# A change to a kernel

A Trainium2 kernel in raw Bass. Each change is traced through the code before it is run; then its result is given, and at the end why.

## The inputs

From the reference program:

~~~python
kernel_name = 'mk_prb_d1_jaxref_r2_e63069'
_drawn_inputs = setup_inputs
def setup_inputs(seed: int=0):
    np.random.seed(seed)
    _w = jnp.asarray
    def _L0_attn_setup():
        import jax, jax.numpy as jnp
        import numpy as np
        B, N, DM, H = (1, 1024, 512, 16)
        CURV = 1.0
        key = jax.random.key(seed)
        ks = jax.random.split(key, 5)
        s = 1.0 / np.sqrt(DM)
        x = jax.random.normal(ks[0], (B, N, DM), dtype=jnp.float32)
        Wq = jax.random.uniform(ks[1], (DM, DM), jnp.float32, -s, s)
        Wk = jax.random.uniform(ks[2], (DM, DM), jnp.float32, -s, s)
        Wv = jax.random.uniform(ks[3], (DM, DM), jnp.float32, -s, s)
        Wo = jax.random.uniform(ks[4], (DM, DM), jnp.float32, -s, s)
        return {'x': x, 'Wq': Wq, 'Wk': Wk, 'Wv': Wv, 'Wo': Wo}
    _L0_attn_in = _L0_attn_setup()
    def _L0_ffn_setup():
        import jax, jax.numpy as jnp
        import numpy as np
        INT4_QMAX = 7.0
        def simulate_quantize_int4(w):
            scale = jnp.max(jnp.abs(w)) / INT4_QMAX
            q = jnp.clip(jnp.round(w / scale), -8.0, 7.0)
            return q * scale
        key = jax.random.key(seed)
        k_x, k_w, k_bias, k_a, k_b = jax.random.split(key, 5)
        d_in, features, rank = (512, 512, 16)
        x = jax.random.normal(k_x, (4, 4096, d_in), dtype=jnp.float32)
        kernel = jax.random.normal(k_w, (d_in, features), dtype=jnp.float32)
        bias = jax.random.normal(k_bias, (features,), dtype=jnp.float32)
        a = jax.random.normal(k_a, (d_in, rank), dtype=jnp.float32) * (1.0 / np.sqrt(d_in))
        b = jax.random.normal(k_b, (rank, features), dtype=jnp.float32) * 0.01
        return {'x': x, 'kernel': kernel, 'bias': bias, 'a': a, 'b': b}
    _L0_ffn_in = _L0_ffn_setup()
    _d = {'L0_attn_x': _L0_attn_in['x'], 'L0_attn_Wq': _L0_attn_in['Wq'], 'L0_attn_Wk': _L0_attn_in['Wk'], 'L0_attn_Wv': _L0_attn_in['Wv'], 'L0_attn_Wo': _L0_attn_in['Wo'], 'L0_ffn_kernel': _L0_ffn_in['kernel'], 'L0_ffn_bias': _L0_ffn_in['bias'], 'L0_ffn_a': _L0_ffn_in['a'], 'L0_ffn_b': _L0_ffn_in['b']}
    _x0 = _d['L0_attn_x']
    _d['L0_attn_x'] = jax.random.normal(jax.random.fold_in(jax.random.key(seed), 1), (8, 1024, 512), dtype=_x0.dtype)
    del _x0
    return _d
def setup_inputs(seed=0):
    import zlib
    import numpy as np
    out = dict(_drawn_inputs(seed))
    spreads = {}
    factors = {'L0_attn_Wq': 8.0,
     'L0_attn_Wk': 8.0,
     'L0_attn_Wv': 8.0,
     'L0_attn_Wo': 8.0,
     'L0_ffn_a': 8.0,
     'L0_ffn_b': 8.0}
    for name, (base, spread) in spreads.items():
        noise = np.random.default_rng([zlib.crc32(name.encode()), seed]).standard_normal(out[name].shape)
        drawn = base * np.exp(spread * noise) if base else spread * noise
        out[name] = jnp.asarray(drawn.astype(out[name].dtype))
    for name, factor in factors.items():
        out[name] = (out[name] * factor).astype(out[name].dtype)
    return out
~~~

## The kernel

This version passes the check below. Parts that the changes do not touch are left out, as marked.

~~~python
import concourse.bass as bass
from concourse import mybir
from contextlib import ExitStack
F32, F16, I32 = mybir.dt.float32, mybir.dt.float16, mybir.dt.int32
ALU = mybir.AluOpType
ACT = mybir.ActivationFunctionType
AX = mybir.AxisListType
ds = bass.ds
B, N, DM, H = 8, 1024, 512, 16
HD = DM // H
P = 128
T = B * N
KC = DM // P
G4 = P // HD
NT = T // P
JC = N // P
HALF = 512
BLK = 512
TPB = BLK // P
NB = T // BLK
RANK = 16
EPS = 1e-5
ROUND = 1.5 * 2.0 ** 23
AUG = 8
ROWS = 3 * HD + AUG
RS = 64.0
CS = RS * RS / 2
NORM_MIN = 16.0
W_TOP = 16.0
LEAD = 3
RING = 5
IN_SLOTS = 56
LATE = 2
POOL_COLS = 1664
class Signals:
    def __init__(self, sem):
        self.sem, self.count = sem, 0
    def done(self, ins, by=1):
        ins.then_inc(self.sem, by)
        self.count += by
        return self.sem, self.count
def wait(engine, *tickets):
    for t in tickets:
        if t is not None:
            engine.wait_ge(*t)
def build(nc, x, wq_t, wk_t, wv_t, wo_t, ffn_w, bias, a_t, b, ident, out):
    ctx = ExitStack()
    with ctx:
        names = ("pe", "act", "dve", "pool", "load", "x", "stack0", "stack1", "feat", "v", "res",
                 "att", "z", "rz", "norm", "raw", "resin0", "resin1", "out0", "out1")
        sems = [ctx.enter_context(nc.semaphore("s_" + n)) for n in names]
        S = {n: Signals(s) for n, s in zip(names, sems)}
        PE, AC, DV, PL = (S[n] for n in ("pe", "act", "dve", "pool"))
        dma = {n: S[n] for n in names[4:]}
        def meet():
            for s in dma.values():
                if s.count:
                    nc.sync.wait_ge(s.sem, s.count)
            nc.all_engine_barrier()
            for s in S.values():
                if s.count:
                    nc.sync.sem_clear(s.sem)
                s.count = 0
            nc.all_engine_barrier()
        def load(name, dst, src):
            return S[name].done(nc.sync.dma_start(dst, src), 16)
        def on_dve(ins):
            t = DV.done(ins)
            wait(nc.vector, t)
            return t
        def scratch(name, shape, dt):
            return nc.dram_tensor(name, shape, dt).ap()
        feat_d = {k: scratch(f"{k}_d", [NB * DM, BLK], F16) for k in ("qh", "ql", "kh", "kl")}
        aug_d = {k: scratch(f"aug_{k}_d", [NB * P, BLK], F16) for k in "qk"}
        v_d = scratch("v_d", [T, DM], F32)
        res_d = scratch("res_d", [T, DM], F32)
        att_d = scratch("att_d", [NB * DM, BLK], F32)
        z_d = scratch("z_d", [NB * H, BLK], F32)
        rz_d = scratch("rz_d", [NB * H, BLK], F32)
        outer_sb = lambda name, shape, dt=F32: ctx.enter_context(nc.sbuf_tensor(name, shape, dt))
# ... lines 81 to 84 left out
        IQ, IK, IV, IO, IF, IVO = 5, 6, 7, 8, 9, 10
        env = dict(locals())
        fast(nc, env)
        r = DV.done(nc.vector.tensor_reduce(flag_all[:, 0:1], flag[:, :], AX.X, ALU.max))
        wait(nc.gpsimd, r)
        r = PL.done(nc.gpsimd.partition_all_reduce(flag_all[:, 1:2], flag_all[:, 0:1], P, bass.bass_isa.ReduceOp.max))
        wait(nc.vector, r)
        DV.done(nc.vector.tensor_copy(flag_int[:, :], flag_all[:, 1:2]))
        wait(nc.vector, (DV.sem, DV.count))
        meet()
        small_norm = nc.values_load(flag_int[0:1, 0:1], min_val=0, max_val=1)
        with nc.If(small_norm > 0):
            general(nc, env)
        nc.end_ifs()
def fast(nc, e):
    S, PE, AC, DV, PL = e["S"], e["PE"], e["AC"], e["DV"], e["PL"]
    meet, load, on_dve = e["meet"], e["load"], e["on_dve"]
    feat_d, aug_d, v_d, res_d, att_d, z_d, rz_d = (e[k] for k in ("feat_d", "aug_d", "v_d", "res_d", "att_d", "z_d", "rz_d"))
    x, out, scale, flag = e["x"], e["out"], e["scale"], e["flag"]
    IQ, IK, IV, IO, IF, IVO = (e[k] for k in ("IQ", "IK", "IV", "IO", "IF", "IVO"))
    with ExitStack() as ctx:
        def sb(name, shape, dt=F32):
            return ctx.enter_context(nc.sbuf_tensor(name, shape, dt))
        def ps(name, cols=HALF):
            return ctx.enter_context(nc.psum_tensor(name, [P, cols], F32))
        W = {k: (sb(f"W{k}h", [P, KC, DM], F16), sb(f"W{k}l", [P, KC, DM], F16)) for k in "qkvof"}
        bias_b, idn, idn16, ones = sb("bias_b", [P, DM]), sb("idn", [P, P]), sb("idn16", [P, P], F16), sb("ones", [P, HD])
        QS = [sb(f"QS{i}", [ROWS, G4, N], F16) for i in range(2)]
        KS = [sb(f"KS{i}", [ROWS, G4, N], F16) for i in range(2)]
        VS = [sb(f"VS{i}", [P, JC, P]) for i in range(2)]
        cosh = sb("cosh", [P, RING, G4 * HALF])
        root = sb("root", [P, 3, G4 * HALF])
        xt = sb("xt", [P, TPB, DM])
        xn = sb("xn", [P, 2, DM])
        xh, xl = sb("xh", [P, 2, KC, P], F16), sb("xl", [P, 2, KC, P], F16)
# ... lines 120 to 122 left out
        feat = {k: sb(f"feat_{k}", [P, KC, 2 * P], F16) for k in ("qh", "ql", "kh", "kl")}
        aug_o = sb("aug_o", [P, 2, 2 * P], F16)
        v_o, f_o = sb("v_o", [P, DM]), sb("f_o", [P, DM])
        stats, mv, ln = sb("stats", [P, TPB, 6]), sb("mv", [P, TPB, 2]), sb("ln", [P, 5, TPB])
        nrm, rcp = sb("nrm", [P, 2, H]), sb("rcp", [P, 3, 2, H])
        o_s, z_s = sb("o_s", [P, HALF]), sb("z_s", [P, HALF])
        raw, rzb = sb("raw", [P, KC, 2 * P]), sb("rzb", [P, KC, 2 * P])
# ... lines 130 to 132 left out
        pU = ps("pU", 4 * HALF)
        pO, pZ = ps("pO"), ps("pZ")
# ... lines 135 to 139 left out
        for k, src in zip("qkvof", (e["wq_t"], e["wk_t"], e["wv_t"], e["wo_t"], e["ffn_w"])):
# ... lines 141 to 188 left out
            def __init__(self):
                self.n, self.readers = 0, [[], []]
# ... lines 191 to 200 left out
                nc.tensor.matmul(bank[:, :], hi(c), wl, start=False, stop=False)
                last = nc.tensor.matmul(bank[:, :], lo(c), wh, start=False, stop=c == KC - 1)
            return PE.done(last)
        def projections(blk, misc):
            t = {}
            t["x"] = load("x", xt[:, :, :], x[ds(blk * BLK, BLK), :].rearrange("(i p) n -> p i n", p=P))
            def moments():
                wait(nc.vector, t["x"])
                for i in range(TPB):
                    r = DV.done(nc.vector.bn_stats(stats[:, i, :], xt[:, i, :]))
                wait(nc.vector, r)
                for i in range(TPB):
                    r = DV.done(nc.vector.bn_aggr(mv[:, i, :], stats[:, i, :]))
                wait(nc.vector, r)
                r = DV.done(nc.vector.tensor_scalar(ln[:, 0, :], mv[:, :, 1], EPS, None, ALU.add))
                wait(nc.scalar, r)
                t["std"] = AC.done(nc.scalar.activation(ln[:, 1, :], ln[:, 0, :], ACT.Sqrt))
            def inverse():
# ... lines 219 to 221 left out
                on_dve(nc.vector.tensor_tensor(ln[:, 4, :], ln[:, 3, :], ln[:, 0, :], ALU.mult))
                on_dve(nc.vector.tensor_scalar(ln[:, 3, :], ln[:, 4, :], -0.5, 1.5, ALU.mult, ALU.add))
                on_dve(nc.vector.tensor_tensor(ln[:, 1, :], ln[:, 2, :], ln[:, 3, :], ALU.mult))
                normalise(0)
                normalise(1)
            def normalise(i):
                wait(nc.vector, t.get(("T", i - 2)))
                t["xn", i] = DV.done(nc.vector.tensor_scalar(xn[:, i % 2, :], xt[:, i, :], mv[:, i, 0:1], ln[:, 1, i:i + 1],
                                                             ALU.subtract, ALU.mult))
                wait(nc.gpsimd, t["xn", i])
                t["xb", i] = PL.done(nc.gpsimd.tensor_tensor(xt[:, i, :], xt[:, i, :], bias_b[:, :], ALU.add))
            def transposes(i):
                def fill():
                    k = t["bank", "T", i] = misc.take()
                    wait(nc.tensor, t["xn", i])
                    for c in range(KC):
                        m = nc.tensor.transpose(pM[k][:, c * P:(c + 1) * P], xn[:, i % 2, c * P:(c + 1) * P], idn[:, :])
                    t["T", i] = PE.done(m)
                def empty():
                    k = t["bank", "T", i]
                    v = pM[k][:, :].rearrange("p (c n) -> p c n", c=KC)
                    wait(nc.vector, t["T", i], t.get(("F", i - 2)))
                    on_dve(nc.vector.tensor_copy(xh[:, i % 2, :, :], v))
                    t["xT", i] = DV.done(nc.vector.tensor_tensor(xl[:, i % 2, :, :], v, xh[:, i % 2, :, :], ALU.subtract))
                    misc.readers[k] = [t["xT", i]]
                    if i + 2 < TPB:
                        normalise(i + 2)
                return [(0, fill), (1, empty)]
            def unit(i, key):
                def fill():
                    k = t["bank", key, i] = misc.take()
                    wait(nc.tensor, t["xT", i])
                    t[key.upper(), i] = product(pM[k], lambda c: xh[:, i % 2, c, :], lambda c: xl[:, i % 2, c, :], W[key])
                return fill
            def qk_unit(i, s):
                key = "qk"[s]
                def empty():
                    k = t["bank", key, i]
                    wait(nc.scalar, t[key.upper(), i], t.get(("TX", s, i - 1)), t.get(("sum", s, i - 1)))
                    r = AC.done(nc.scalar.activation(qk[:, s, :], pM[k][:, :], ACT.Copy, scale=scale[:, IQ + s:IQ + s + 1]))
                    misc.readers[k] = [r]
                    wait(nc.scalar, r)
                    t["sq", s, i] = AC.done(nc.scalar.activation(sqr[:, s, :], qk[:, s, :], ACT.Square))
                def norm():
                    wait(nc.vector, t["sq", s, i], t.get(("augd", i - 1)))
                    t["sum", s, i] = DV.done(nc.vector.tensor_reduce(nrm[:, s, :], sqr[:, s, :].rearrange("p (h d) -> p h d", h=H), AX.X, ALU.add))
                    if s == 1:
                        features(i)
                return [(0, unit(i, key)), (1, empty), (3, norm)]
            def features(i):
                wait(nc.vector, t["sum", 1, i])
                fl = flag[:, :].rearrange("p (s h) -> p s h", s=2)
                DV.done(nc.vector.scalar_tensor_tensor(out=fl, in0=nrm[:, :, :], scalar=NORM_MIN, in1=fl, op0=ALU.is_lt, op1=ALU.max))
                on_dve(nc.vector.tensor_scalar(rcp[:, 0, :, :], nrm[:, :, :], NORM_MIN, 1.0, ALU.max, ALU.subtract))
                on_dve(nc.vector.reciprocal(rcp[:, 1, :, :], rcp[:, 0, :, :]))
                on_dve(nc.vector.tensor_tensor(rcp[:, 2, :, :], nrm[:, :, :], rcp[:, 1, :, :], ALU.mult))
                R, M = rcp[:, 1, :, :], rcp[:, 2, :, :]
                v = qk[:, :, :].rearrange("p s (h d) -> p s h d", h=H)
                for s, factor in ((0, -2.0 * RS), (1, RS)):
                    t["scaled", i] = DV.done(nc.vector.scalar_tensor_tensor(
                        out=v[:, s], in0=v[:, s], scalar=factor, in1=R[:, s, :].unsqueeze(2).to_broadcast([P, H, HD]),
                        op0=ALU.mult, op1=ALU.mult))
                wait(nc.vector, t.get(("AU", i - 1)))
                two = lambda a: a.unsqueeze(2).to_broadcast([P, H, 2])
                q, k = aug[:, 0, :, :], aug[:, 1, :, :]
                for dst, full in ((q[:, :, 0:2], M[:, 0, :]), (q[:, :, 3:5], R[:, 0, :]), (k[:, :, 0:3:2], R[:, 1, :]), (k[:, :, 3:6:2], M[:, 1, :])):
# ... lines 288 to 316 left out
                    wait(nc.tensor, t["scaled", i])
# ... lines 318 to 330 left out
            def aug_unit(i):
# ... lines 332 to 338 left out
                def empty():
# ... lines 340 to 344 left out
                    if i % 2:
                        cols = slice((i // 2) * 2 * P, (i // 2 + 1) * 2 * P)
                        wait(nc.sync, r, t["fl", 0, i], t["fl", 1, i])
                        for key, f in feat.items():
                            load("feat", feat_d[key][ds(blk * DM, DM), cols].rearrange("(g p) n -> p g n", p=P), f[:, :, :])
                        for s in range(2):
                            t["feat_stored"] = load("feat", aug_d["qk"[s]][ds(blk * P, P), cols], aug_o[:, s, :])
                return [(0, fill), (1, empty)]
            units = [[(0, moments), (3, inverse)], [], [], transposes(0), []]
            for i in range(TPB):
                units += [qk_unit(i, 0), qk_unit(i, 1), v_unit(i), f_unit(i)]
                units.append(transposes(i + 1) if i + 1 < TPB else [])
                units += [feature_unit(i, 0), feature_unit(i, 1), aug_unit(i)]
            return units
        def output(blk, misc):
            t = {}
            rows = ds(blk * H, H)
            flat = lambda d: d[rows, :].rearrange("r (q n) -> (r q) n", q=P // H)
            t["z"] = load("z", zc[:, 0, :], flat(z_d))
            def divisors():
                wait(nc.vector, t["z"])
                r = DV.done(nc.vector.reciprocal(zc[:, 1, :], zc[:, 0, :]))
                wait(nc.sync, r)
                t["rz"] = load("rz", flat(rz_d), zc[:, 1, :])
            def fetch(i):
                cols = slice(i * 2 * P, (i + 1) * 2 * P)
                wait(nc.sync, t["rz"], t.get(("a", i - 1)))
                load("raw", raw[:, :, :], att_d[ds(blk * DM, DM), cols].rearrange("(g p) n -> p g n", p=P))
                for h in range(G4):
                    src = rz_d[rows, cols].rearrange("(g h) n -> h g n", h=G4)[h:h + 1].to_broadcast([HD, KC, 2 * P])
                    t["raw", i] = load("raw", rzb[h * HD:(h + 1) * HD, :, :], src)
            def divide(i):
                wait(nc.vector, t["raw", i], t.get(("O", 2 * i - 1)))
                on_dve(nc.vector.tensor_tensor(raw[:, :, :], raw[:, :, :], rzb[:, :, :], ALU.mult))
                on_dve(nc.vector.tensor_copy(ah[:, :, :], raw[:, :, :]))
                t["a", i] = DV.done(nc.vector.tensor_tensor(al[:, :, :], raw[:, :, :], ah[:, :, :], ALU.subtract))
            def tile(i):
                cols = slice(i % 2 * P, (i % 2 + 1) * P)
                def fill():
                    k = t["bank", i] = misc.take()
                    wait(nc.sync, t.get(("stored", i - 2)))
                    t["res", i] = load(f"resin{i % 2}", res_i[:, i % 2, :], res_d[ds(blk * BLK + i * P, P), :])
                    wait(nc.tensor, t["a", i // 2])
                    t["O", i] = product(pM[k], lambda c: ah[:, c, cols], lambda c: al[:, c, cols], W["o"])
                def empty():
                    k = t["bank", i]
                    wait(nc.vector, t["O", i], t["res", i])
                    r = DV.done(nc.vector.scalar_tensor_tensor(out=res_i[:, i % 2, :], in0=pM[k][:, :], scalar=scale[:, IVO:IVO + 1],
                                                               in1=res_i[:, i % 2, :], op0=ALU.mult, op1=ALU.add))
                    misc.readers[k] = [r]
                    wait(nc.sync, r)
                    t["stored", i] = load(f"out{i % 2}", out[ds(blk * BLK + i * P, P), :], res_i[:, i % 2, :])
                return [(0, fill), (1, empty)]
            return [[(0, divisors), (1, lambda: fetch(0))], [(3, lambda: divide(0)), (4, lambda: fetch(1))]], \
                [tile(0), tile(1), [(0, lambda: divide(1))], tile(2), tile(3)]
        class Schedule:
            def __init__(self):
                self.parts = {}
            def unit(self, slot, unit, stretch=1):
                for delay, part in unit:
                    self.parts.setdefault(slot + (delay if stretch else min(delay, 1)), []).append(part)
            def issue(self, slot):
                for part in self.parts.pop(slot, []):
                    part()
            def finish(self):
                for slot in sorted(self.parts):
                    self.issue(slot)
        def load_stack(i, group):
            batch, g = group // KC, group % KC
            name = f"stack{i}"
            for half in range(2):
                blk = batch * 2 + half
                cols = slice(half * HALF, (half + 1) * HALF)
                src = lambda k: feat_d[k][ds(blk * DM + g * P, P), :].rearrange("(h p) n -> p h n", p=HD)
                norm = lambda s: aug_d[s][ds(blk * P + g * G4 * AUG, G4 * AUG), :].rearrange("(h p) n -> p h n", p=AUG)
                for r, (kq, kk) in enumerate((("qh", "kh"), ("qh", "kl"), ("ql", "kh"))):
                    load(name, QS[i][r * HD:(r + 1) * HD, :, cols], src(kq))
                    load(name, KS[i][r * HD:(r + 1) * HD, :, cols], src(kk))
                load(name, QS[i][3 * HD:ROWS, :, cols], norm("q"))
                load(name, KS[i][3 * HD:ROWS, :, cols], norm("k"))
            return load(name, VS[i][:, :, :], v_d[ds(batch * N, N), ds(g * P, P)].rearrange("(j p) d -> p j d", p=P))
        def attention(m, blk_in, blk_out, prefetch):
            misc, plan = Misc(), Schedule()
            ready = [None, load_stack(1, m * 2 + 1)]
            QUADS = 2 * 2 * JC
            SLOTS = 2 * QUADS + 8
            if blk_in is not None:
                units = projections(blk_in, misc)
                for n, u in enumerate(units):
                    plan.unit(2 + n * IN_SLOTS // len(units), u)
            if blk_out is not None:
                head, tail = output(blk_out, misc)
                for n, u in enumerate(head):
                    plan.unit(4 + 8 * n, u)
                for n, u in enumerate(tail):
                    plan.unit(IN_SLOTS + 3 + 2 * n, u)
            QK, CL, SQ, RT, WP, WD, PV, OZ = {}, {}, {}, {}, {}, {}, {}, {}
            stored = None
            def distances(t):
                q, pair = t // 2, t % 2
                gi, half, j = q // (2 * JC), q // JC % 2, q % JC
                wait(nc.tensor, CL.get(t - 2), ready[gi] if q % (2 * JC) == 0 and pair == 0 else None)
                for h in (2 * pair, 2 * pair + 1):
                    col = (t % 2) * 2 * HALF + (h % 2) * HALF
                    mm = nc.tensor.matmul(pU[:, col:col + HALF], KS[gi][:, h, j * P:(j + 1) * P],
                                          QS[gi][:, h, half * HALF:(half + 1) * HALF], start=True, stop=True)
                QK[t] = PE.done(mm)
            def clamp(t):
                q, pair = t // 2, t % 2
                wait(nc.vector, QK[t], PV.get(q - RING))
                cols = slice(pair * 2 * HALF, (pair + 1) * 2 * HALF)
                CL[t] = DV.done(nc.vector.tensor_scalar(cosh[:, q % RING, cols], pU[:, cols], CS, None, ALU.max))
            def square(q):
                wait(nc.scalar, CL[2 * q + 1], WP.get(q - 3), WD.get(q - 3))
                SQ[q] = AC.done(nc.scalar.activation(root[:, q % 3, :], cosh[:, q % RING, :], ACT.Square))
            def sinh(q):
                wait(nc.scalar, SQ[q])
                RT[q] = AC.done(nc.scalar.activation(root[:, q % 3, :], root[:, q % 3, :], ACT.Sqrt, bias=-CS * CS))
            def weights_pool(q):
                c = slice(0, POOL_COLS)
                wait(nc.gpsimd, RT[q])
                WP[q] = PL.done(nc.gpsimd.tensor_tensor(cosh[:, q % RING, c], cosh[:, q % RING, c], root[:, q % 3, c], ALU.subtract))
            def weights_dve(q):
                c = slice(POOL_COLS, G4 * HALF)
                wait(nc.vector, RT[q])
                WD[q] = DV.done(nc.vector.tensor_tensor(cosh[:, q % RING, c], cosh[:, q % RING, c], root[:, q % 3, c], ALU.subtract))
            def sums(q):
                nonlocal stored
                gi, half, j = q // (2 * JC), q // JC % 2, q % JC
                wait(nc.tensor, WP[q], WD[q], OZ.get(q // JC - 1) if j == 0 else None)
                for h in range(G4):
                    nc.tensor.matmul(pO[h * HD:(h + 1) * HD, :], VS[gi][:, j, h * HD:(h + 1) * HD],
                                     cosh[:, q % RING, h * HALF:(h + 1) * HALF], start=j == 0, stop=j == JC - 1)
                for h in range(G4):
                    mm = nc.tensor.matmul(pZ[h * HD:(h + 1) * HD, :], ones[:, :],
                                          cosh[:, q % RING, h * HALF:(h + 1) * HALF], start=j == 0, stop=j == JC - 1)
                PV[q] = PE.done(mm)
                if j == JC - 1:
                    wait(nc.scalar, PV[q], stored)
                    AC.done(nc.scalar.copy(o_s[:, :], pO[:, :]))
                    r = OZ[q // JC] = AC.done(nc.scalar.copy(z_s[:, :], pZ[:, :]))
                    group = m * 2 + gi
                    batch, g = group // KC, group % KC
                    blk = batch * 2 + half
                    wait(nc.sync, r)
                    load("att", att_d[ds(blk * DM + g * P, P), :], o_s[:, :])
                    stored = load("att", z_d[ds(blk * H + g * G4, G4), :], z_s[0:P:HD, :])
            distances(0)
            for s in range(SLOTS):
                if s + 1 < 2 * QUADS:
                    distances(s + 1)
                if s < 2 * QUADS:
                    clamp(s)
                if s % 2 == 0 and 0 <= s // 2 - 1 < QUADS:
                    square(s // 2 - 1)
                if s % 2 and 0 <= s // 2 - 2 < QUADS:
                    sinh(s // 2 - 2)
                    weights_pool(s // 2 - 2)
                if s % 2 and 0 <= s // 2 - 3 < QUADS:
                    weights_dve(s // 2 - 3)
                if s % 2 == 0 and 0 <= s // 2 - 4 < QUADS:
                    sums(s // 2 - 4)
                    if s // 2 - 4 == QUADS // 2 - 1 and prefetch:
                        wait(nc.sync, PV[QUADS // 2 - 1])
                        load_stack(0, m * 2 + 2)
                plan.issue(s)
            plan.finish()
            meet()
        def units_only(blk_in=None, blk_out=None):
            misc, plan = Misc(), Schedule()
            if blk_in is not None:
                units = projections(blk_in, misc)
            if blk_out is not None:
                head, tail = output(blk_out, misc)
                units = head + [[], []] + tail
            for n, u in enumerate(units):
                plan.unit(n, u, stretch=0)
            plan.finish()
            meet()
        LOOPS = B * KC // 2
        with nc.Fori(0, LEAD) as m:
            units_only(blk_in=m)
        load_stack(0, 0)
        meet()
        with nc.Fori(0, LATE) as m:
            attention(m, m + LEAD, None, True)
        with nc.Fori(LATE, LOOPS - LEAD) as m:
            attention(m, m + LEAD, m - LATE, True)
        with nc.Fori(LOOPS - LEAD, LOOPS - 1) as m:
            attention(m, None, m - LATE, True)
        attention(LOOPS - 1, None, LOOPS - 1 - LATE, False)
        with nc.Fori(LOOPS - LATE, LOOPS) as m:
            units_only(blk_out=m)
def general(nc, e):
    S, PE, AC, DV, PL = e["S"], e["PE"], e["AC"], e["DV"], e["PL"]
    meet, load, on_dve = e["meet"], e["load"], e["on_dve"]
    x, out, scale, v_d, res_d = e["x"], e["out"], e["scale"], e["v_d"], e["res_d"]
    IV = e["IV"]
    with ExitStack() as ctx:
        def sb(name, shape, dt=F32):
            return ctx.enter_context(nc.sbuf_tensor(name, shape, dt))
        q_t, k_t, o_t = (nc.dram_tensor(n, [DM, T], F32).ap() for n in ("q_t", "k_t", "o_t"))
# ... lines 547 to 550 left out
        stats, mv, small = sb("g_stats", [P, 6]), sb("g_mv", [P, 2]), sb("g_small", [P, 8])
        KF, QF = sb("KF", [96, N]), sb("QF", [96, N])
# ... lines 553 to 556 left out
        pA, pB, pC, pD, pE = (ctx.enter_context(nc.psum_tensor(f"g_p{n}", [P, HALF], F32)) for n in range(5))
        for dst, src in ((Wq, e["wq_t"]), (Wk, e["wk_t"]), (Wo, e["wo_t"])):
# ... lines 559 to 662 left out
def kernel(L0_attn_x, L0_attn_Wq, L0_attn_Wk, L0_attn_Wv, L0_attn_Wo, L0_ffn_kernel, L0_ffn_bias, L0_ffn_a, L0_ffn_b):
# ... lines 664 to 677 left out
    args = {k: nc.dram_tensor(f"in_{k}", a.shape, F32, kind="ExternalInput").ap() for k, a in arrays.items()}
    out = nc.dram_tensor("out_0", (T, DM), F32, kind="ExternalOutput").ap()
# ... lines 680 to 683 left out
~~~

## The check

Each version is built for the chip and then run in the instruction-level simulator with its race detector on. The run must end, and the outputs must be finite and agree with the reference within bounds. A version can fail by a data race, a semaphore race, a deadlock, NaN or inf, wrong values, a read of memory that it has not written, or a refusal by the build. The simulator fills memory that was never written with NaN and refuses most reads of bytes that still belong to an earlier tile.

## Change 1, to the kernel above

~~~diff
--- before.py
+++ after.py
@@ -27,10 +27,15 @@
 CS = RS * RS / 2
 NORM_MIN = 16.0
 W_TOP = 16.0
-LEAD = 3
-RING = 5
-IN_SLOTS = 56
+LEAD = 4
 LATE = 2
+RING = 4
+QUADS = 2 * 2 * JC
+TILES = 2 * QUADS
+HANDOVER = 8
+PREFETCH = 40
+IN_FIRST, IN_SLOTS = 9, 52
+OUT_FIRST, OUT_STEP = 22, 6
 POOL_COLS = 1664
 class Signals:
     def __init__(self, sem):
@@ -39,6 +44,14 @@
         ins.then_inc(self.sem, by)
         self.count += by
         return self.sem, self.count
+class Current:
+    def __init__(self, signals, name):
+        self.signals, self.name = signals, name
+    def done(self, ins):
+        return self.signals[self.name].done(ins)
+    def all(self):
+        s = self.signals[self.name]
+        return s.sem, s.count
 def wait(engine, *tickets):
     for t in tickets:
         if t is not None:
@@ -46,16 +59,23 @@
 def build(nc, x, wq_t, wk_t, wv_t, wo_t, ffn_w, bias, a_t, b, ident, out):
     ctx = ExitStack()
     with ctx:
-        names = ("pe", "act", "dve", "pool", "load", "x", "stack0", "stack1", "feat", "v", "res",
-                 "att", "z", "rz", "norm", "raw", "resin0", "resin1", "out0", "out1")
-        sems = [ctx.enter_context(nc.semaphore("s_" + n)) for n in names]
-        S = {n: Signals(s) for n, s in zip(names, sems)}
-        PE, AC, DV, PL = (S[n] for n in ("pe", "act", "dve", "pool"))
-        dma = {n: S[n] for n in names[4:]}
+        engines = ("pe", "act", "dve", "pool")
+        transfers = ("load", "x", "feat", "v", "res", "z", "rz", "raw", "resin0", "resin1", "out0", "out1")
+        stages = ("QK", "CL", "SQ", "RT", "WP", "WD", "PV", "OZ", "att", "stack0", "stack1", "met", "clear")
+        semaphore = lambda n: ctx.enter_context(nc.semaphore("s_" + n))
+        sets = [{n: Signals(semaphore(f"{n}_{i}")) for n in engines + transfers} for i in range(2)]
+        stage_sems = [{n: semaphore(f"{n}_{i}") for n in stages} for i in range(2)]
+        S = dict(sets[0])
+        current = {n: Current(S, n) for n in engines}
+        PE, AC, DV, PL = (current[n] for n in engines)
+        def use(i):
+            S.update(sets[i])
+            for s in S.values():
+                s.count = 0
         def meet():
-            for s in dma.values():
-                if s.count:
-                    nc.sync.wait_ge(s.sem, s.count)
+            for n in transfers:
+                if S[n].count:
+                    nc.sync.wait_ge(S[n].sem, S[n].count)
             nc.all_engine_barrier()
             for s in S.values():
                 if s.count:
@@ -90,7 +110,7 @@
         r = PL.done(nc.gpsimd.partition_all_reduce(flag_all[:, 1:2], flag_all[:, 0:1], P, bass.bass_isa.ReduceOp.max))
         wait(nc.vector, r)
         DV.done(nc.vector.tensor_copy(flag_int[:, :], flag_all[:, 1:2]))
-        wait(nc.vector, (DV.sem, DV.count))
+        wait(nc.vector, DV.all())
         meet()
         small_norm = nc.values_load(flag_int[0:1, 0:1], min_val=0, max_val=1)
         with nc.If(small_norm > 0):
@@ -101,6 +121,7 @@
     meet, load, on_dve = e["meet"], e["load"], e["on_dve"]
     feat_d, aug_d, v_d, res_d, att_d, z_d, rz_d = (e[k] for k in ("feat_d", "aug_d", "v_d", "res_d", "att_d", "z_d", "rz_d"))
     x, out, scale, flag = e["x"], e["out"], e["scale"], e["flag"]
+    use, sets, stage_sems, transfers, engines = (e[k] for k in ("use", "sets", "stage_sems", "transfers", "engines"))
     IQ, IK, IV, IO, IF, IVO = (e[k] for k in ("IQ", "IK", "IV", "IO", "IF", "IVO"))
     with ExitStack() as ctx:
         def sb(name, shape, dt=F32):
@@ -113,7 +134,7 @@
         KS = [sb(f"KS{i}", [ROWS, G4, N], F16) for i in range(2)]
         VS = [sb(f"VS{i}", [P, JC, P]) for i in range(2)]
         cosh = sb("cosh", [P, RING, G4 * HALF])
-        root = sb("root", [P, 3, G4 * HALF])
+        root = sb("root", [P, RING, G4 * HALF])
         xt = sb("xt", [P, TPB, DM])
         xn = sb("xn", [P, 2, DM])
         xh, xl = sb("xh", [P, 2, KC, P], F16), sb("xl", [P, 2, KC, P], F16)
@@ -201,9 +222,10 @@
                 nc.tensor.matmul(bank[:, :], hi(c), wl, start=False, stop=False)
                 last = nc.tensor.matmul(bank[:, :], lo(c), wh, start=False, stop=c == KC - 1)
             return PE.done(last)
-        def projections(blk, misc):
-            t = {}
-            t["x"] = load("x", xt[:, :, :], x[ds(blk * BLK, BLK), :].rearrange("(i p) n -> p i n", p=P))
+        def load_x(blk):
+            return load("x", xt[:, :, :], x[ds(blk * BLK, BLK), :].rearrange("(i p) n -> p i n", p=P))
+        def projections(blk, misc, loaded_x):
+            t = {"x": loaded_x}
             def moments():
                 wait(nc.vector, t["x"])
                 for i in range(TPB):
@@ -409,111 +431,162 @@
             def finish(self):
                 for slot in sorted(self.parts):
                     self.issue(slot)
-        def load_stack(i, group):
+        def load_stack(i, group, sem):
             batch, g = group // KC, group % KC
-            name = f"stack{i}"
+            count = 0
+            def fetch(dst, src):
+                nonlocal count
+                nc.sync.dma_start(dst, src).then_inc(sem, 16)
+                count += 16
             for half in range(2):
                 blk = batch * 2 + half
                 cols = slice(half * HALF, (half + 1) * HALF)
                 src = lambda k: feat_d[k][ds(blk * DM + g * P, P), :].rearrange("(h p) n -> p h n", p=HD)
                 norm = lambda s: aug_d[s][ds(blk * P + g * G4 * AUG, G4 * AUG), :].rearrange("(h p) n -> p h n", p=AUG)
                 for r, (kq, kk) in enumerate((("qh", "kh"), ("qh", "kl"), ("ql", "kh"))):
-                    load(name, QS[i][r * HD:(r + 1) * HD, :, cols], src(kq))
-                    load(name, KS[i][r * HD:(r + 1) * HD, :, cols], src(kk))
-                load(name, QS[i][3 * HD:ROWS, :, cols], norm("q"))
-                load(name, KS[i][3 * HD:ROWS, :, cols], norm("k"))
-            return load(name, VS[i][:, :, :], v_d[ds(batch * N, N), ds(g * P, P)].rearrange("(j p) d -> p j d", p=P))
-        def attention(m, blk_in, blk_out, prefetch):
-            misc, plan = Misc(), Schedule()
-            ready = [None, load_stack(1, m * 2 + 1)]
-            QUADS = 2 * 2 * JC
-            SLOTS = 2 * QUADS + 8
-            if blk_in is not None:
-                units = projections(blk_in, misc)
-                for n, u in enumerate(units):
-                    plan.unit(2 + n * IN_SLOTS // len(units), u)
-            if blk_out is not None:
-                head, tail = output(blk_out, misc)
-                for n, u in enumerate(head):
-                    plan.unit(4 + 8 * n, u)
-                for n, u in enumerate(tail):
-                    plan.unit(IN_SLOTS + 3 + 2 * n, u)
-            QK, CL, SQ, RT, WP, WD, PV, OZ = {}, {}, {}, {}, {}, {}, {}, {}
-            stored = None
-            def distances(t):
+                    fetch(QS[i][r * HD:(r + 1) * HD, :, cols], src(kq))
+                    fetch(KS[i][r * HD:(r + 1) * HD, :, cols], src(kk))
+                fetch(QS[i][3 * HD:ROWS, :, cols], norm("q"))
+                fetch(KS[i][3 * HD:ROWS, :, cols], norm("k"))
+            fetch(VS[i][:, :, :], v_d[ds(batch * N, N), ds(g * P, P)].rearrange("(j p) d -> p j d", p=P))
+            return count
+        STACK = 17 * 16
+        STORES = 2 * 16
+        class Attention:
+            def __init__(self, m, i, before=None):
+                self.m, self.i, self.sem, self.before = m, i, stage_sems[i], before
+            def ticket(self, name, n):
+                per = TILES if name in ("QK", "CL") else QUADS if name != "OZ" else QUADS // JC
+                if n < 0:
+                    return self.before.ticket(name, n + per) if self.before else None
+                return self.sem[name], n + 1
+            def signal(self, name, ins):
+                ins.then_inc(self.sem[name], 1)
+            def distances(self, t):
                 q, pair = t // 2, t % 2
                 gi, half, j = q // (2 * JC), q // JC % 2, q % JC
-                wait(nc.tensor, CL.get(t - 2), ready[gi] if q % (2 * JC) == 0 and pair == 0 else None)
+                wait(nc.tensor, self.ticket("CL", t - 2))
+                if t == 0:
+                    wait(nc.tensor, (stage_sems[1 - self.i]["stack0"], STACK))
+                if t == TILES // 2:
+                    wait(nc.tensor, (self.sem["stack1"], STACK))
                 for h in (2 * pair, 2 * pair + 1):
                     col = (t % 2) * 2 * HALF + (h % 2) * HALF
                     mm = nc.tensor.matmul(pU[:, col:col + HALF], KS[gi][:, h, j * P:(j + 1) * P],
                                           QS[gi][:, h, half * HALF:(half + 1) * HALF], start=True, stop=True)
-                QK[t] = PE.done(mm)
-            def clamp(t):
+                self.signal("QK", mm)
+            def clamp(self, t):
                 q, pair = t // 2, t % 2
-                wait(nc.vector, QK[t], PV.get(q - RING))
+                wait(nc.vector, self.ticket("QK", t), self.ticket("WP", q - RING), self.ticket("WD", q - RING))
                 cols = slice(pair * 2 * HALF, (pair + 1) * 2 * HALF)
-                CL[t] = DV.done(nc.vector.tensor_scalar(cosh[:, q % RING, cols], pU[:, cols], CS, None, ALU.max))
-            def square(q):
-                wait(nc.scalar, CL[2 * q + 1], WP.get(q - 3), WD.get(q - 3))
-                SQ[q] = AC.done(nc.scalar.activation(root[:, q % 3, :], cosh[:, q % RING, :], ACT.Square))
-            def sinh(q):
-                wait(nc.scalar, SQ[q])
-                RT[q] = AC.done(nc.scalar.activation(root[:, q % 3, :], root[:, q % 3, :], ACT.Sqrt, bias=-CS * CS))
-            def weights_pool(q):
-                c = slice(0, POOL_COLS)
-                wait(nc.gpsimd, RT[q])
-                WP[q] = PL.done(nc.gpsimd.tensor_tensor(cosh[:, q % RING, c], cosh[:, q % RING, c], root[:, q % 3, c], ALU.subtract))
-            def weights_dve(q):
-                c = slice(POOL_COLS, G4 * HALF)
-                wait(nc.vector, RT[q])
-                WD[q] = DV.done(nc.vector.tensor_tensor(cosh[:, q % RING, c], cosh[:, q % RING, c], root[:, q % 3, c], ALU.subtract))
-            def sums(q):
-                nonlocal stored
+                self.signal("CL", nc.vector.tensor_scalar(cosh[:, q % RING, cols], pU[:, cols], CS, None, ALU.max))
+            def square(self, q):
+                wait(nc.scalar, self.ticket("CL", 2 * q + 1), self.ticket("PV", q - RING))
+                self.signal("SQ", nc.scalar.activation(root[:, q % RING, :], cosh[:, q % RING, :], ACT.Square))
+            def sinh(self, q):
+                wait(nc.scalar, self.ticket("SQ", q))
+                self.signal("RT", nc.scalar.activation(root[:, q % RING, :], root[:, q % RING, :], ACT.Sqrt, bias=-CS * CS))
+            def weights(self, name, engine, q, c):
+                wait(engine, self.ticket("RT", q))
+                self.signal(name, engine.tensor_tensor(root[:, q % RING, c], cosh[:, q % RING, c], root[:, q % RING, c], ALU.subtract))
+            def sums(self, q):
                 gi, half, j = q // (2 * JC), q // JC % 2, q % JC
-                wait(nc.tensor, WP[q], WD[q], OZ.get(q // JC - 1) if j == 0 else None)
+                wait(nc.tensor, self.ticket("WP", q), self.ticket("WD", q))
+                if j == 0:
+                    wait(nc.tensor, self.ticket("OZ", q // JC - 1))
                 for h in range(G4):
                     nc.tensor.matmul(pO[h * HD:(h + 1) * HD, :], VS[gi][:, j, h * HD:(h + 1) * HD],
-                                     cosh[:, q % RING, h * HALF:(h + 1) * HALF], start=j == 0, stop=j == JC - 1)
+                                     root[:, q % RING, h * HALF:(h + 1) * HALF], start=j == 0, stop=j == JC - 1)
                 for h in range(G4):
                     mm = nc.tensor.matmul(pZ[h * HD:(h + 1) * HD, :], ones[:, :],
-                                          cosh[:, q % RING, h * HALF:(h + 1) * HALF], start=j == 0, stop=j == JC - 1)
-                PV[q] = PE.done(mm)
+                                          root[:, q % RING, h * HALF:(h + 1) * HALF], start=j == 0, stop=j == JC - 1)
+                self.signal("PV", mm)
                 if j == JC - 1:
-                    wait(nc.scalar, PV[q], stored)
-                    AC.done(nc.scalar.copy(o_s[:, :], pO[:, :]))
-                    r = OZ[q // JC] = AC.done(nc.scalar.copy(z_s[:, :], pZ[:, :]))
-                    group = m * 2 + gi
+                    n = q // JC
+                    stores = (self.sem["att"], n * STORES) if n else (stage_sems[1 - self.i]["att"], QUADS // JC * STORES)
+                    wait(nc.scalar, self.ticket("PV", q), stores if n or self.before else None)
+                    nc.scalar.copy(o_s[:, :], pO[:, :])
+                    self.signal("OZ", nc.scalar.copy(z_s[:, :], pZ[:, :]))
+                    group = self.m * 2 + gi
                     batch, g = group // KC, group % KC
                     blk = batch * 2 + half
-                    wait(nc.sync, r)
-                    load("att", att_d[ds(blk * DM + g * P, P), :], o_s[:, :])
-                    stored = load("att", z_d[ds(blk * H + g * G4, G4), :], z_s[0:P:HD, :])
-            distances(0)
-            for s in range(SLOTS):
-                if s + 1 < 2 * QUADS:
-                    distances(s + 1)
-                if s < 2 * QUADS:
-                    clamp(s)
-                if s % 2 == 0 and 0 <= s // 2 - 1 < QUADS:
-                    square(s // 2 - 1)
-                if s % 2 and 0 <= s // 2 - 2 < QUADS:
-                    sinh(s // 2 - 2)
-                    weights_pool(s // 2 - 2)
-                if s % 2 and 0 <= s // 2 - 3 < QUADS:
-                    weights_dve(s // 2 - 3)
-                if s % 2 == 0 and 0 <= s // 2 - 4 < QUADS:
-                    sums(s // 2 - 4)
-                    if s // 2 - 4 == QUADS // 2 - 1 and prefetch:
-                        wait(nc.sync, PV[QUADS // 2 - 1])
-                        load_stack(0, m * 2 + 2)
+                    wait(nc.sync, self.ticket("OZ", n))
+                    for dst, src in ((att_d[ds(blk * DM + g * P, P), :], o_s[:, :]), (z_d[ds(blk * H + g * G4, G4), :], z_s[0:P:HD, :])):
+                        nc.sync.dma_start(dst, src).then_inc(self.sem["att"], 16)
+            def stages(self, s):
+                def run(stage, q):
+                    body = self if q >= 0 else self.before
+                    if body and q < QUADS:
+                        stage(body, q % QUADS)
+                if self.m is not None:
+                    if s == 0:
+                        self.distances(0)
+                    if s + 1 < TILES:
+                        self.distances(s + 1)
+                    self.clamp(s)
+                if s % 2:
+                    run(Attention.sinh, s // 2 - 2)
+                    run(lambda b, q: b.weights("WP", nc.gpsimd, q, slice(0, POOL_COLS)), s // 2 - 2)
+                    run(lambda b, q: b.weights("WD", nc.vector, q, slice(POOL_COLS, G4 * HALF)), s // 2 - 3)
+                else:
+                    run(Attention.square, s // 2 - 1)
+                    run(Attention.sums, s // 2 - 4)
+        def finish_stages(last):
+            use(1 - last.i)
+            rest = Attention(None, 1 - last.i, last)
+            for s in range(8):
+                rest.stages(s)
+            nc.sync.wait_ge(last.sem["att"], QUADS // JC * STORES)
+        def attention(m, i, before, blk_in, blk_out, prefetch):
+            use(i)
+            mine, other = stage_sems[i], stage_sems[1 - i]
+            body = Attention(m, i, before)
+            misc, plan = Misc(), Schedule()
+            if blk_in is not None:
+                units = projections(blk_in, misc, load_x(blk_in))
+                for n, u in enumerate(units):
+                    plan.unit(IN_FIRST + n * IN_SLOTS // len(units), u)
+            for s in range(TILES):
+                body.stages(s)
+                if s == HANDOVER:
+                    for engine, names in ((nc.tensor, ("QK", "PV")), (nc.vector, ("CL", "WD")), (nc.scalar, ("SQ", "RT", "OZ")), (nc.gpsimd, ("WP",))):
+                        if before:
+                            for n in names:
+                                engine.wait_ge(other[n], TILES if n in ("QK", "CL") else QUADS // JC if n == "OZ" else QUADS)
+                        engine.sem_inc(mine["met"], 1)
+                    nc.sync.wait_ge(mine["met"], 4)
+                    if before:
+                        nc.sync.wait_ge(other["att"], QUADS // JC * STORES)
+                        nc.sync.wait_ge(other["stack1"], STACK)
+                    nc.sync.wait_ge(other["stack0"], STACK)
+                    for sem in [*other.values(), *(g.sem for g in sets[1 - i].values())]:
+                        nc.sync.sem_clear(sem)
+                    nc.sync.sem_inc(mine["clear"], 1)
+                    for engine in (nc.tensor, nc.vector, nc.scalar, nc.gpsimd):
+                        engine.wait_ge(mine["clear"], 1)
+                    load_stack(1, m * 2 + 1, mine["stack1"])
+                    if blk_out is not None:
+                        head, tail = output(blk_out, misc)
+                        for n, u in enumerate(head):
+                            plan.unit(HANDOVER + 1 + 8 * n, u)
+                        for n, u in enumerate(tail):
+                            plan.unit(OUT_FIRST + OUT_STEP * n, u)
+                if s == PREFETCH and prefetch:
+                    wait(nc.sync, body.ticket("PV", QUADS // 2 - 1))
+                    load_stack(0, m * 2 + 2, mine["stack0"])
                 plan.issue(s)
             plan.finish()
-            meet()
+            for engine, name in zip((nc.tensor, nc.scalar, nc.vector, nc.gpsimd), engines):
+                wait(engine, current_count(name))
+            for name in transfers:
+                wait(nc.sync, current_count(name))
+            return body
+        def current_count(name):
+            return (S[name].sem, S[name].count) if S[name].count else None
         def units_only(blk_in=None, blk_out=None):
             misc, plan = Misc(), Schedule()
             if blk_in is not None:
-                units = projections(blk_in, misc)
+                units = projections(blk_in, misc, load_x(blk_in))
             if blk_out is not None:
                 head, tail = output(blk_out, misc)
                 units = head + [[], []] + tail
@@ -521,19 +594,31 @@
                 plan.unit(n, u, stretch=0)
             plan.finish()
             meet()
-        LOOPS = B * KC // 2
+        BODIES = B * KC // 2
         with nc.Fori(0, LEAD) as m:
             units_only(blk_in=m)
-        load_stack(0, 0)
+        load_stack(0, 0, stage_sems[1]["stack0"])
+        even = Attention(0, 0)
+        odd = Attention(0, 1)
+        attention(0, 0, None, LEAD, None, True)
+        even.m = 0
+        attention(1, 1, even, 1 + LEAD, None, True)
+        with nc.Fori(1, (BODIES - LEAD) // 2) as n:
+            odd.m, even.m = n * 2 - 1, n * 2
+            attention(n * 2, 0, odd, n * 2 + LEAD, n * 2 - LATE, True)
+            attention(n * 2 + 1, 1, even, n * 2 + 1 + LEAD, n * 2 + 1 - LATE, True)
+        with nc.Fori((BODIES - LEAD) // 2, BODIES // 2 - 1) as n:
+            odd.m, even.m = n * 2 - 1, n * 2
+            attention(n * 2, 0, odd, None, n * 2 - LATE, True)
+            attention(n * 2 + 1, 1, even, None, n * 2 + 1 - LATE, True)
+        odd.m, even.m = BODIES - 3, BODIES - 2
+        attention(BODIES - 2, 0, odd, None, BODIES - 2 - LATE, True)
+        odd.m = BODIES - 1
+        attention(BODIES - 1, 1, even, None, BODIES - 1 - LATE, False)
+        finish_stages(odd)
+        use(0)
         meet()
-        with nc.Fori(0, LATE) as m:
-            attention(m, m + LEAD, None, True)
-        with nc.Fori(LATE, LOOPS - LEAD) as m:
-            attention(m, m + LEAD, m - LATE, True)
-        with nc.Fori(LOOPS - LEAD, LOOPS - 1) as m:
-            attention(m, None, m - LATE, True)
-        attention(LOOPS - 1, None, LOOPS - 1 - LATE, False)
-        with nc.Fori(LOOPS - LATE, LOOPS) as m:
+        with nc.Fori(BODIES - LATE, BODIES) as m:
             units_only(blk_out=m)
 def general(nc, e):
     S, PE, AC, DV, PL = e["S"], e["PE"], e["AC"], e["DV"], e["PL"]
~~~

### Trace

1. The hunks, in order.
 - Constants: LEAD 3 to 4, RING 5 to 4; QUADS = 32, TILES = 64, HANDOVER 8, PREFETCH 40 and new slot constants.
 - `Current`: PE, AC, DV and PL now look their semaphore up in `S`.
 - `build`: two sets of 16 semaphores, two sets of 13 stage semaphores, `use(i)`, and `meet` over `transfers`.
 - Flag wait: `DV.all()`.
 - `fast`: unpacks new names; `root` goes from 3 to RING slots.
 - `projections`: takes an already issued load of `xt`.
 - `load_stack`: signals a given semaphore.
 - `Attention`: stages use per-stage counts, and the weights go into `root` instead of `cosh`.
 - `attention`: no `meet`; the previous body's last stages run in the next body, and a handover at s = 8 clears the other sets.
 - `finish_stages`: drains the last body.
 - Driver: bodies in pairs of even and odd.

2. Space and names. `cosh` loses one slot of 2048 fp32 (8 KiB) and `root` gains one, so the net is zero. The semaphores number 2*16 + 2*13 = 58, against the 256 on the core, of which some are reserved. `env = dict(locals())` follows the definitions of `use`, `sets`, `stage_sems`, `transfers` and `engines`, so the unpacking finds them.

3. Stack count. Each half makes 3*2 + 2 = 8 fetches, two halves 16, plus VS gives 17, so 17*16 = 272 = STACK. Body 0 waits for `stage_sems[1]["stack0"]`, which is what `load_stack(0, 0, stage_sems[1]["stack0"])` increments. Body 1 (i = 1) waits for `stage_sems[0]["stack0"]`, incremented by body 0's prefetch through `mine["stack0"]`. The counts match.

4. Ring reuse. Does `clamp(q)` overwrite a `cosh` slot still being read? Its readers are square, WP and WD of q-4. Clamp waits for WP and WD of q-4, and both follow RT, which follows SQ. Does `square(q)` overwrite a `root` slot still being multiplied? It waits for `PV` of q-4. PV(q-4) is issued at s = 2q and square(q) at s = 2q+2. Both close, and the issue order creates no cycle. WD(q-4) is issued on Vector at s = 2q-1, ahead of clamp(q) at s = 2q.

5. Body boundary. In body 1, stages with negative q run as `even`: square(31) at s = 0, sinh(30) and WP(30) at s = 1, sinh(31) at s = 3, WD(31) at s = 5, sums(31) at s = 6. All of these precede s = 8. `distances(0)` waits for `ticket("CL", -2)`, which is before's CL(62) with value 63, so pU columns are free.

6. Handover clear. Each compute engine waits for its own final counts in `other`, then increments `mine["met"]`; Sync waits for 4, for att 128, for stack1 and stack0, and then clears every semaphore in `other`. Engines then wait for `mine["clear"]` >= 1. The earlier waits on `other` come first in each engine's stream, so the clear is ordered against those. The projections parts start at slot 9, so fresh `Misc` readers cannot race the old body's bank readers. The early `load_x` follows Sync's waits on all transfers. The lines of f_unit that read `xt` last are left out, so that link is not judged.

7. Which waits on `other` are issued after s = 8? `clamp` reaches q = 4 at s = 8 and uses q-RING = 0, its own. `square(3)` is issued at s = 8, before the handover block, with PV(-1); square(4) at s = 10 uses PV(0). `OZ(-1)` is waited for in sums(0) at s = 8, also before the block. The last candidate is the store wait in `sums`:
 `stores = (self.sem["att"], n * STORES) if n else (stage_sems[1 - self.i]["att"], QUADS // JC * STORES)`
 `wait(nc.scalar, self.ticket("PV", q), stores if n or self.before else None)`
 It runs when j == 7. For n = 0 that is q = 7, so s = 22.

8. By hand. Body 0 has `before` None, so sums(7) there waits for no store. It issues stores for n = 0, 1, 2 in its own slots, at s = 22, 38 and 54. Its n = 3 store is issued at s = 6 of body 1, so `stage_sems[0]["att"]` reaches 4*32 = 128. At s = 8 of body 1, Sync waits for 128 and runs `nc.sync.sem_clear(sem)` on `other.values()`, att among them. The value is 0.

9. Can anything raise it again before Scalar's wait at s = 22? Increments go to `self.sem["att"]`, and from there on `self` is body 1, whose semaphores are set 1. Set 0's att is next incremented in body 2, and Scalar's stream has to pass body 1 first. Could Scalar reach the wait before the clear? No: `engine.wait_ge(mine["clear"], 1)` stands at s = 8 in Scalar's stream, and `clear` is incremented after the clears. So Scalar waits for 0 >= 128 for ever, on every schedule. This is ordered by `clear`, so it is no race between clear and wait.

10. The effect spreads. OZ(0) of body 1 never arrives, so Sync stops at `wait(nc.sync, self.ticket("OZ", n))`; Tensor stops at sums(8), which needs OZ(0). The rest follows.

11. Remaining places. `finish_stages` builds `rest = Attention(None, 1 - last.i, last)` and calls `stages(0..7)`. `run` picks `self` for q >= 0. At s = 2, `square(0)` of `rest` would wait for CL >= 2 in set 0, which the last body cleared and nothing increments. That is a second endless wait, met later if ever reached.

12. Block order. With LEAD 4, body 1's prefetch of group 4 reads batch 1, blocks 2 and 3, both made by the `units_only` loop. Body 3's prefetch of group 8 needs blocks 4 and 5, from bodies 0 and 1. These close.

13. Weighing. The wait for 128 on an already cleared `att` semaphore in body 1 is certain and comes ahead of the drain's fault. No printed line in body 0 or early body 1 shows a race or refusal. The forecast is that the run stops with Scalar, Tensor and Sync blocked.

Verdict before the run: it deadlocks (chance of passing: 3 in 100).

### Result

The version deadlocked.

~~~text
DeadlockException: Deadlock detected!
simulate(): machine quiescent with 55 timeline(s) still parked — deadlock:
  core 0 I-3237: parked on SemWait { wait: SyncWait { sync_type: semaphore, id: 140, ant_name: Some("s_att_0"), wait_mode: sem_ge_imm, wait_value: Some(128), wait_reg: None }, receive_overhead_ns: 8 }
  core 0 I-3240: parked on SemWait { wait: SyncWait { sync_type: semaphore, id: 152, ant_name: Some("s_OZ_1"), wait_mode: sem_ge_imm, wait_value: Some(1), wait_reg: None }, receive_overhead_ns: 0 }
  core 0 I-3260: parked on SemWait { wait: SyncWait { sync_type: semaphore, id: 148, ant_name: Some("s_RT_1"), wait_mode: sem_ge_imm, wait_value: Some(10), wait_reg: None }, receive_overhead_ns: 35 }
  core 0 I-3282: parked on SemWait { wait: SyncWait { sync_type: semaphore, id: 152, ant_name: Some("s_OZ_1"), wait_mode: sem_ge_imm, wait_value: Some(1), wait_reg: None }, receive_overhead_ns: 29 }
[cut]
~~~

## Trying a fix

Steps 8 and 9 found it: I-3237 is parked on s_att_0 for 128 after the handover cleared it; I-3240 and I-3282 await s_OZ_1 behind it. The list is cut. The `clear` ticket already orders Scalar after those stores, so that wait must go. Step 11's drain needs mending too.

~~~diff
--- before.py
+++ after.py
@@ -504,6 +504,6 @@
                 if j == JC - 1:
                     n = q // JC
-                    stores = (self.sem["att"], n * STORES) if n else (stage_sems[1 - self.i]["att"], QUADS // JC * STORES)
-                    wait(nc.scalar, self.ticket("PV", q), stores if n or self.before else None)
+                    stores = (self.sem["att"], n * STORES) if n else None
+                    wait(nc.scalar, self.ticket("PV", q), stores)
                     nc.scalar.copy(o_s[:, :], pO[:, :])
                     self.signal("OZ", nc.scalar.copy(z_s[:, :], pZ[:, :]))
@@ -517,5 +517,5 @@
                 def run(stage, q):
                     body = self if q >= 0 else self.before
-                    if body and q < QUADS:
+                    if body and body.m is not None and q < QUADS:
                         stage(body, q % QUADS)
                 if self.m is not None:
~~~

Sync waits for `att` 128 before it clears, and Scalar passes `clear` before the copies at s = 22, so `o_s` and `z_s` stay protected. The `body.m` test leaves only the last body's stages in `finish_stages`. No count or space changes. The unsignalled copy of `pO` relies on Scalar's queue order, and left-out readers of `xt` could hide a race with the early `load_x`; both seem less likely than a pass. Chance of passing: 77 in 100.

The patched version passed the check.

The run confirms that both endless waits are gone: the one on `s_att_0` and, since the run ended, the drain's. The patched version was not run on a chip. The patch cures the fault and gives up no overlap and no part of the change. The `body.m` hunk was not run alone. The doubt about `xt` was a guess at left-out lines; no race was reported.

## Why change 1 failed

The deciding rule comes from the code: a cleared semaphore cannot meet an old count unless new increments raise it to that count again, and here none can come before the wait has passed. Before the change, `stored` started at None in every body, and `meet()` at the body's end waited for the `att` transfers, so the first copy needed no ticket from the body before. A second rule holds for the drain: an object that issues no work of its own must run no stage for q >= 0, since nothing will raise the counts those stages wait for. The same clear and wait would hang a chip; not run.

The trace in hindsight. Steps 7 to 9 decided it, and they hold. The recounts agree: 17*16 = 272, 2*16 + 2*13 = 58, and q = 7, 15, 23 store at slots 22, 38, 54.

Step 10's blocked Sync and Tensor fit the two `s_OZ_1` lines. Step 11's second fault is real in the code, though the first run stopped before it; the patched version skips the stages of `rest` through `body.m is not None`. Step 6 left the last reader of `xt` open because of the omitted `f_unit` lines; the patched version passed with the early `load_x` unchanged, so the race detector found nothing there.

To carry over. When per-loop semaphores are cleared at a handover inside the next body, list every wait on the cleared set by its place in each engine's stream, and check that no wait for a count from before the clear stands after the signal by which that engine lets the clear go ahead (here its increment of `met`). Waits for counts that are raised anew after the clear may follow the engine's wait for `clear`. Check also that a drain object without work of its own runs no stage for q >= 0.
